# A change to a kernel

A Trainium2 kernel in raw Bass. Each change is traced through the code before it is run; then its result is given, and at the end why.

## The inputs

The reference program's inputs, by name, type and shape:

~~~text
L0_attn_x: float32 [16, 256, 128]
L0_attn_W_el: float32 [128, 24]
L0_attn_b_el: float32 [24]
L0_attn_W_le: float32 [24, 128]
L0_attn_b_le: float32 [128]
L0_ffn_router_w: float32 [64, 128]
L0_ffn_e_bias: float32 [64]
L0_ffn_Wg: float32 [64, 128, 64]
L0_ffn_Wu: float32 [64, 128, 64]
L0_ffn_Wd: float32 [64, 64, 128]
L0_ffn_SWg: float32 [128, 128]
L0_ffn_SWu: float32 [128, 128]
L0_ffn_SWd: float32 [128, 128]
~~~

## The kernel

This version passes the check below. Parts that the changes do not touch are left out, as marked.

~~~python
from contextlib import ExitStack
import concourse.bass as bass
from concourse import mybir
ALU = mybir.AluOpType
ACT = mybir.ActivationFunctionType
AX = mybir.AxisListType
F32 = mybir.dt.float32
F32R = mybir.dt.float32r
BF16 = mybir.dt.bfloat16
I32 = mybir.dt.int32
P = 128
D = 128
CODE = 24
CHECK = 12
NE = 64
NG = 8
GE = NE // NG
TOPG = 4
DI = 64
PAIR = 2
NPAIR = NE // PAIR
SCALE = 2.5
LN_EPS = 1e-5
FD_EPS = 1e-10
SCALES = (2, 4, 8, 16, 32)
BIG = 3.0e38
SIG_HALF = 2.0 ** -24
BIT = 16
C_IDENT = 0
C_DFT = 128
C_HB = 256
C_WB = 384
C_IOTA = 576
C_KA = 640
C_KA2 = 641
C_EIDX = 642
C_ONE = 643
C_LX = 644
C_NRM = 649
C_NEGT = 654
C_PAT = 655
NCONST = 656
K_FOLD = 0
K_TRI = 128
K_LEVEL_OF = 256
K_LEVEL = 310
K_LATER = 339
K_ID = 371
K_CODE = 403
K_PACK = 404
K_UP = 408
NSORT = 536
FIRST = ((0, 1), (0, 1), (0, 1), (0, 1))
SECOND = ((2, 3, 4), (2, 3, 4), (2, 3, 4), (2, 3, 4))
PA = 5
LV = NPAIR - PA + 1
X_COEF = D + 4
XW = X_COEF + NE
NS = 4
def recurrent_block_kernel(nc, x, const, sort_const, w_el, wle_pad, bel_col, router_t, e_bias, wgu, wd, shared, out):
    T = x.shape[0]
    NT = T // P
    NCH = 4
    CT = NT // NCH
    RT = NT // 2
    QT = NT // 4
    BLK = 512
    TB = BLK // P
    NB = T // BLK
    HB = NB // 2
    SEG = 2 * BLK
    ST = SEG // P
    LAG = 3
    x_rows = x.rearrange("(p j) e -> p (j e)", j=NT)
    out_rows = out.rearrange("(p j) e -> p (j e)", j=NT)
    coef_dram = nc.dram_tensor("coef_by_expert", [NE, T], F32).ap()
    rows_dram = nc.dram_tensor("rows_sorted", [T, XW], F32).ap()
    rank_dram = nc.dram_tensor("coef_by_rank_sorted", [NE + PAIR, T], F32).ap()
    moe_dram = nc.dram_tensor("moe_rows", [T, D], F32).ap()
    moe_rows = moe_dram.rearrange("(p j) e -> p (j e)", j=NT)
    with ExitStack() as ctx:
        def sb(name, shape, dt=F32):
            return ctx.enter_context(nc.sbuf_tensor(name, shape, dt))
        def sem(name):
            return ctx.enter_context(nc.semaphore(name))
        gu_ps = ctx.enter_context(nc.psum_tensor("gu_ps", [P, 4, BLK], F32))
        y_ps = ctx.enter_context(nc.psum_tensor("y_ps", [P, 4, BLK], F32))
        def shared_place(tensors):
            with ExitStack() as until:
                return [until.enter_context(nc.sbuf_tensor(n, s, dt)) for n, s, dt in tensors]
        (x_sb,) = shared_place([("x_sb", [P, NT * D], F32)])
        xs_h = [sb(f"xs_h{b}", [P, SEG], F32R) for b in range(2)]
        xs_l = [sb(f"xs_l{b}", [P, SEG], F32R) for b in range(2)]
        masked = x_sb[:, 0:RT * NE].rearrange("p (t e) -> p t e", e=NE)
        taken = x_sb[:, RT * NE:2 * RT * NE].rearrange("p (t e) -> p t e", e=NE)
        blk = x_sb[0:1, 2 * RT * NE:2 * RT * NE + SCALES[-1] ** 2]
        n_b, n_g = NE - PAIR * PA, LV + 1
        level_of = x_sb[:, 0:NT * n_b].rearrange("p (j r) -> p j r", r=n_b)
        picked = x_sb[:, 0:NT * LV].rearrange("p (j b) -> p j b", b=LV)
        reach = x_sb[:, NT * n_b:NT * (n_b + n_g)].rearrange("p (j b) -> p j b", b=n_g)
        ahead = x_sb[:, NT * (n_b + n_g):NT * (n_b + n_g + NT)].rearrange("p (j i) -> p j i", i=NT)
        cst = sb("cst", [P, NCONST])
        srt = sb("srt", [P, NSORT])
        wel_sb = sb("wel_sb", [P, CODE])
        bel_sb = sb("bel_sb", [P, 1])
        bel_t = sb("bel_t", [P, 1])
        rt_sb = sb("rt_sb", [P, NE])
        eb_sb = sb("eb_sb", [P, NE])
        bn6 = sb("bn6", [P, NT, 6])
        mv = sb("mv", [P, NT, 2])
        std = sb("std", [P, NT])
        rstd = sb("rstd", [P, NT])
        xc = sb("xc", [P, NT, XW])
        xh = sb("xh", [P, T], F32R)
        xl = sb("xl", [P, T], F32R)
        flat = xc[:, :, :].rearrange("p j e -> p (j e)")
        xr = [flat[:, b * ST * X_COEF:(b + 1) * ST * X_COEF].rearrange("p (t e) -> p t e", e=X_COEF) for b in range(2)]
        xr_coef = [flat[:, 2 * ST * X_COEF + b * ST * NE:2 * ST * X_COEF + (b + 1) * ST * NE] for b in range(2)]
        yr = flat[:, 2 * ST * XW:2 * ST * XW + SEG]
        moe_back = flat[:, 0:T]
        gt = [flat[:, T + b * BLK:T + (b + 1) * BLK] for b in range(2)]
        nmr = sb("nmr", [P, NT])
        ext = sb("ext", [P, 2, NT])
        mm2 = sb("mm2", [P, 2])
        mmr = sb("mmr", [P, 2])
        den = sb("den", [1, 2])
        sums = sb("sums", [1, 8])
        mean = sb("mean", [1, 8])
        cnt = sb("cnt", [1, 8])
        lns = sb("lns", [1, 8])
        dimc = sb("dimc", [P, 2])
        ang = sb("ang", [P, 16])
        cel = sb("cel", [P, CODE])
        hb_bf = sb("hb_bf", [P, P], BF16)
# ... lines 135 to 198 left out
        WP = 3 * D
# ... lines 200 to 297 left out
        coef_s_ready = sem("coef_s_ready")
        coef_s_out = sem("coef_s_out")
        xs_h_ready = sem("xs_h_ready")
        xs_ready = sem("xs_ready")
        ids_ready = sem("ids_ready")
        misc_full = sem("misc_full")
        raw_a_in = [sem(f"raw_a_in{b}") for b in range(2)]
        wa_h_ready = sem("wa_h_ready")
        wa_l_ready = sem("wa_l_ready")
        cb_a_in = [sem(f"cb_a_in{b}") for b in range(3)]
        raw_gu_in = [sem(f"raw_gu_in{b}") for b in range(2)]
        raw_wd_in = [sem(f"raw_wd_in{b}") for b in range(2)]
        gu_h_ready = sem("gu_h_ready")
        gu_l_ready = sem("gu_l_ready")
        wd_h_ready = sem("wd_h_ready")
        wd_l_ready = sem("wd_l_ready")
        cb_s_in = [sem(f"cb_s_in{b}") for b in range(2)]
        gu_ready = sem("gu_ready")
        silu_ready = sem("silu_ready")
        sgc_ready = sem("sgc_ready")
        h_ready = sem("h_ready")
        hh_ready = sem("hh_ready")
        hl_ready = sem("hl_ready")
        down_done = sem("down_done")
        y_free = sem("y_free")
        yr_ready = [sem(f"yr_ready{b}") for b in range(2)]
        yr_out = [sem(f"yr_out{b}") for b in range(2)]
        x_again = sem("x_again")
        moe_in = [sem(f"moe_in{s}") for s in range(NS)]
        summed = sem("summed")
        sum_ready = sem("sum_ready")
        gate_ready = sem("gate_ready")
        gs_ready = sem("gs_ready")
        res_ready = sem("res_ready")
        res_out = [sem(f"res_out{i}") for i in range(4)]
        block = ctx.enter_context(nc.Block())
        listing = y_ps[:, 3, :]
        extremes_t = y_ps[0:1, 0, 0:2 * P].rearrange("p (i n) -> p i n", i=2)
        S_BANK = (2, 3, 0, 1, 0, 1, 2, 3)
        g_bank = gu_ps[:, 0, :]
        misc = gu_ps[:, 3, :]
        def y_bank(b):
            return gu_ps[:, 1 + b, :]
        def u_bank(q):
            return y_ps[:, q, :]
        RANK_BANK = (gu_ps[:, 1, :], gu_ps[:, 2, :], gu_ps[:, 3, :], y_ps[:, 2, :])
        def tile(buf, j):
            return buf[:, j * D:(j + 1) * D]
        def xn_tile(j):
            return xc[:, j, 0:D]
        def columns(s, b):
            return slice(s * SEG + b * BLK, s * SEG + (b + 1) * BLK)
        def block_columns(k):
            return slice(k * BLK, (k + 1) * BLK)
        first_units = [(s, b, p) for s in range(NS) for p in (None, *FIRST[s]) for b in range(2)]
        second_units = [(s, b, p) for s in range(NS) for p in SECOND[s] for b in range(2)]
        N1, N2 = len(first_units), len(second_units)
        begin_1 = [first_units.index((s, 0, None)) for s in range(NS)] + [N1]
        begin_2 = [second_units.index((s, 0, SECOND[s][0])) for s in range(NS)] + [N2]
        cb_uses = [(1, s, p) for s in range(NS) for p in FIRST[s]] + [(2, s, p) for s in range(NS) for p in SECOND[s]]
        cb_use = {what: a for a, what in enumerate(cb_uses)}
        n_uses_1 = sum(len(FIRST[s]) for s in range(NS))
        def weigher(n):
            if first_units[n][2] is None:
                return None
            return "pool" if n < 4 or n >= N1 - 2 else "dve"
        def weighed(n):
            return sum(weigher(i) == "pool" for i in range(n + 1))
        BEHIND = N1 - weighed(N1 - 1)
        LAST_DVE = 8
        turns = [("coef", 0), ("x", 0, 0), ("x", 0, 1)]
        for s in range(NS):
            if s + 1 < NS:
                turns += [("coef", s + 1), ("x", s + 1, 0), ("x", s + 1, 1)]
            if s > 0:
                turns += [("y", s - 1, 0), ("y", s - 1, 1)]
        turns += [("y", NS - 1, 0), ("y", NS - 1, 1)]
        for k in range(0, NB, 2):
            turns += [("add", k), ("add", k + 1), ("back", k), ("back", k + 1)]
        turn = {what: i for i, what in enumerate(turns)}
        ADD_AT = (12, 13, 16, 17, 21, 22)
        BACK_AT = (14, 15, 19, 20)
        def segments(eng):
            packed = eng.value_load(depths[0:1, 0:1], min_val=0, max_val=32 ** NS - 1)
            doubles = [eng.snap(packed // 32 ** s % 32 // 2 + 1, min_val=1, max_val=16) for s in range(NS)]
            first = [N1]
            for s in range(NS):
                first.append(eng.snap(doubles[s] * 4 + first[s], min_val=N1 + 4, max_val=N1 + 4 * 16 * (s + 1)))
            return first, doubles
        def later_doubles(eng, first, doubles, body):
            with eng.Fori(1, 17, 4) as begin:
                with eng.If(begin < doubles):
                    with eng.Fori(begin, begin + 4) as i:
                        with eng.If(i < doubles):
                            body(eng.snap(i * 4 + first, min_val=N1 + 4, max_val=N1 + 4 * 80))
        @block.sync
        def _(sp):
            w = TB * D
            for g in range(NB):
                sp.dma_start(x_sb[:, g * w:(g + 1) * w], x_rows[:, g * w:(g + 1) * w]).then_inc(x_in[g], 16)
                if g == 5:
                    sp.dma_start(cst[:, :], const).then_inc(cst_in, 16)
                    sp.dma_start(rt_sb[:, :], router_t).then_inc(rt_in, 16)
            for dst, src in ((wel_sb, w_el), (wle_sb, wle_pad), (bel_sb, bel_col), (sraw, shared)):
                sp.dma_start(dst[:, :], src).then_inc(small_in, 16)
            sp.dma_start(eb_sb[:, :], e_bias.to_broadcast([P, NE])).then_inc(small_in, 16)
            sp.dma_start(srt[:, :], sort_const).then_inc(srt_in, 16)
            sp.wait_ge(zero_ready, 1)
            sp.dma_start(rank_dram[NE:NE + PAIR, :].rearrange("r (q n) -> (r q) n", n=NE), zeros[:, :])\
              .then_inc(zero_rows_out, 16)
            by_tile = coef_dram.rearrange("e (c t a p) -> e c t a p", c=NCH, a=2, p=P)
            for c in range(NCH):
                sp.wait_ge(coeft_ready, c + 1)
                for a in range(2):
                    sp.dma_start(by_tile[:, c, :, a, :],
                                 coef_t[a * NE:(a + 1) * NE, c, :].rearrange("e (t p) -> e t p", p=P)
                                 ).then_inc(coeft_out[c], 16)
            sp.wait_ge(order_ready, 1)
            def experts(k):
                both = sp.value_load(order[0:1, k:k + 1], min_val=0, max_val=NE * NE - 1)
                return [sp.snap(both % NE, min_val=0, max_val=NE - 1), sp.snap(both // NE, min_val=0, max_val=NE - 1)]
            def load_a_weights(i, chosen):
                to = raw_a[i % 2]
                gate_up = to[:, 0:2 * D].rearrange("p (what m i) -> p m what i", what=2, m=PAIR)
                for m, e in enumerate(chosen):
                    pick = bass.ds(e, 1)
                    sp.dma_start(gate_up[:, m], wgu[pick].rearrange("a h w i -> (a h) w i")).then_inc(raw_a_in[i % 2], 16)
                    sp.dma_start(to[m * DI:(m + 1) * DI, 2 * D:3 * D],
                                 wd[pick].rearrange("a i h -> (a i) h")).then_inc(raw_a_in[i % 2], 16)
            def load_a_coefs(a, chosen, s):
                for m, e in enumerate(chosen):
                    sp.dma_start(cb_a[a % 3][m * DI:(m + 1) * DI, :],
                                 coef_dram[bass.ds(e, 1), s * SEG:(s + 1) * SEG].to_broadcast([DI, SEG])
                                 ).then_inc(cb_a_in[a % 3], 16)
            def load_gate_up(chosen, b):
                for m, e in enumerate(chosen):
                    sp.dma_start(raw_gu[b][:, m * D:(m + 1) * D],
                                 wgu[bass.ds(e, 1)].rearrange("a h w i -> (a h) (w i)")).then_inc(raw_gu_in[b], 16)
            def load_down(chosen, b):
                for m, e in enumerate(chosen):
                    sp.dma_start(raw_wd[b][m:P:PAIR, :],
                                 wd[bass.ds(e, 1)].rearrange("a i h -> (a i) h")).then_inc(raw_wd_in[b], 16)
            def load_s_coefs(s, j):
                k = PA + j
                sp.dma_start(cb_s[j % 2],
                             rank_dram[PAIR * k:PAIR * (k + 1), s * SEG:(s + 1) * SEG].unsqueeze(0)
                             .to_broadcast([DI, PAIR, SEG])).then_inc(cb_s_in[j % 2], 16)
            def first_done(a):
                _, s, p = cb_uses[a]
                return first_units.index((s, 1, p)) + 1
            def coefs_of_use(a):
                _, s, p = cb_uses[a]
                if a >= 3:
                    sp.wait_ge(h_ready, first_done(a - 3))
                load_a_coefs(a, chosen[p], s)
            chosen = [experts(0)]
            load_a_weights(0, chosen[0])
            for c in range(NCH):
                sp.wait_ge(coeft_out[c], 32)
            coefs_of_use(0)
            chosen.append(experts(1))
            load_a_weights(1, chosen[1])
# ... lines 460 to 479 left out
            def load_segment(s):
                if s >= 2:
                    sp.wait_ge(ids_ready, s - 1)
                rows = rows_dram[s * SEG:(s + 1) * SEG].rearrange("(p t) e -> p t e", t=ST)
                sp.dma_start(xr_coef[s % 2].rearrange("p (t e) -> p t e", e=NE), rows[:, :, X_COEF:XW]
                             ).then_inc(xr_in[s % 2], 16)
                sp.dma_start(xr[s % 2], rows[:, :, 0:X_COEF]).then_inc(xr_in[s % 2], 16)
            def store_coefs(s):
                sp.wait_ge(coef_s_ready, s + 1)
                for a in range(2):
                    sp.dma_start(rank_by_tile[:, s, :, a, :],
                                 coef_s[a * NE:(a + 1) * NE, :].rearrange("r (i p) -> r i p", p=P)).then_inc(coef_s_out, 16)
# ... lines 492 to 498 left out
            def segment(s):
                n0 = first[s]
                def use(j):
                    if s > 0 or j >= 2:
                        sp.wait_ge(sgc_ready, n0 + (2 * j - BEHIND - 2))
                    load_s_coefs(s, j)
                def use_down(j, chosen):
                    if s > 0 or j >= 2:
                        sp.wait_ge(wd_l_ready, n0 + (2 * j - N1 - 2))
                    load_down(chosen, j % 2)
                def gate_up(j, chosen):
                    if s > 0 or j >= 2:
                        sp.wait_ge(gu_l_ready, n0 + (2 * j - N1 - 2))
                    load_gate_up(chosen, j % 2)
                def double(i, even):
                    if s > 0 or i > 0:
                        odd = experts(PA + 2 * i + 1)
                        gate_up(2 * i + 1, odd)
                    else:
                        odd = second
                    if i == 0:
# ... lines 520 to 525 left out
                    if 2 * i + 2 < NPAIR - PA:
# ... lines 527 to 532 left out
                        with sp.Else():
                            gate_up(2 * i + 2, begin)
                            use(2 * i + 1)
                            use_down(2 * i + 1, odd)
                    else:
                        gate_up(2 * i + 2, begin)
                        use(2 * i + 1)
                        use_down(2 * i + 1, odd)
                double(0, begin)
            for s in range(NS):
# ... lines 543 to 547 left out
                segment(s)
            end = first[NS]
            sp.wait_ge(gu_l_ready, end - N1)
            load_gate_up(second, 1)
            def later_b_coefs(p):
                _, s, i = cb_uses[n_uses_1 + p]
                done = 2 * (p - 3) + 2
                if done <= LAST_DVE:
                    sp.wait_ge(h_ready, end + done)
                else:
                    sp.wait_ge(sgc_ready, end + (done - LAST_DVE - BEHIND))
                load_a_coefs(n_uses_1 + p, chosen[i], s)
            def store(k):
                sp.wait_ge(res_ready, k + 1)
                sp.dma_start(out_rows[:, block_columns(k)], res[k % 4]).then_inc(res_out[k % 4], 16)
            later_b_coefs(3)
            sp.wait_ge(gu_ready, 2 * end)
            for k in range(NB):
                sp.dma_start(x_sb[:, block_columns(k)], x_rows[:, block_columns(k)]).then_inc(x_again, 16)
# ... lines 567 to 581 left out
        def _(pe):
            def mm3(out_ap, lhs, rhs, start=True):
                (lh, ll), (rh, rl) = lhs, rhs
                pe.matmul(out_ap, ll, rh, start=start, stop=False, skip_group_check=True)
                pe.matmul(out_ap, lh, rl, start=False, stop=False, skip_group_check=True)
                return pe.matmul(out_ap, lh, rh, start=False, stop=True, skip_group_check=True)
            pe.wait_ge(cst_in, 16)
            def transposes(g):
                pe.wait_ge(xn_dve_ready, g + 1)
                pe.wait_ge(xn_act_ready, g + 1)
                if g >= 4:
                    pe.wait_ge(xfull_ready, g - 3)
                for t in range(TB):
                    last = pe.transpose(gu_ps[:, g % 4, t * P:(t + 1) * P], xn_tile(g * TB + t), ident)
                last.then_inc(xt_ready, 1)
            def logits(g):
                pe.wait_ge(xl_ready, g + 1)
                if g == 0:
                    pe.wait_ge(rt_l_ready, 1)
                for t in range(TB):
                    j = g * TB + t
                    at = j % CT * NE
                    last = mm3(y_ps[:, j // CT, at:at + NE], (tile(xh, j), tile(xl, j)), (rt_h[:, :], rt_l[:, :]))
                last.then_inc(logit_ready, 1)
# ... lines 606 to 625 left out
            def turn_coefs(c):
                pe.wait_ge(score_ready, c + 1)
                for t in range(CT // 2):
                    j = c * CT + 2 * t
                    last = pe.transpose(y_ps[:, c, t * P:(t + 1) * P],
                                        coef[:, j:j + 2, :].rearrange("p t e -> p (t e)"), ident)
                last.then_inc(coeft_ps_ready, 1)
# ... lines 633 to 657 left out
            def count_uses():
                pe.wait_ge(coeft_ready, NCH)
                pe.wait_ge(srt_in, 16)
                for c in range(NCH):
                    last = pe.matmul(listing[:, 0:1], srt[:, K_FOLD:K_FOLD + P], uses[:, c:c + 1], start=(c == 0),
                                     stop=(c == NCH - 1))
                last.then_inc(used_ps_ready, 1)
            def spread_keys():
                pe.wait_ge(key_ready, 1)
                pe.transpose(listing[:, NE:2 * NE], ukey[0:NE, 0:1].to_broadcast([NE, P]), ident[0:NE, 0:NE])\
                  .then_inc(row_ready, 1)
            def list_experts():
                pe.wait_ge(place_ready, 1)
                pe.matmul(listing[0:1, 2 * NE:3 * NE], cst[0:NE, C_EIDX:C_EIDX + 1], place[0:NE, 0:NE],
                          start=True, stop=True).then_inc(order_ps_ready, 1)
            def rank_coefs(c):
                for t in range(CT // 2):
                    last = pe.matmul(RANK_BANK[c][:, t * P:(t + 1) * P], coef_t[:, c, t * P:(t + 1) * P], place[:, :],
                                     start=True, stop=True)
                last.then_inc(by_rank_ps_ready, 1)
            pe.wait_ge(circ_l_ready, 1)
            pe.wait_ge(wle_l_ready, 1)
            def filtered(g):
                at = slice(g * BLK, (g + 1) * BLK)
                if g == 2:
                    pe.wait_ge(pat_ready, 2)
                if 4 <= g < 6:
                    pe.wait_ge(s_ready, g - 1)
                mm3(gu_ps[:, S_BANK[g], :], (circ_h[:, :], circ_l[:, :]), (xh[:, at], xl[:, at]))
            def decoded(g):
                q, c = g // 2, g % 2
                o = gu_ps[:, S_BANK[g], :]
                if g < 2:
                    pe.wait_ge(corr_ready, c + 1)
                cc = corr[:, c * BLK:(c + 1) * BLK]
                pe.matmul(o, wle_l[:, q * D:(q + 1) * D], cc, start=False, stop=False, skip_group_check=True)
                pe.matmul(o, wle_h[:, q * D:(q + 1) * D], cc, start=False, stop=True,
                          skip_group_check=True).then_inc(s_ps_ready, 1)
# ... lines 696 to 714 left out
            def parts(h, l):
                return (h[:, 0:2 * D], l[:, 0:2 * D]), (h[:, 2 * D:3 * D], l[:, 2 * D:3 * D])
            SHARED = parts(sw_h, sw_l)
            A = [parts(wa_h[i], wa_l[i]) for i in range(3)]
            GU = [(gu_h[b], gu_l[b]) for b in range(2)]
            WD = [(wd_h[b][:, :], wd_l[b][:, :]) for b in range(2)]
            def gate_up(n, w, moving, at, q):
                if not (isinstance(n, int) and n == 0):
                    pe.wait_ge(silu_ready, n)
                (wh, wl), (mh, ml) = w, moving
                for what, to in ((0, g_bank), (1, u_bank(q))):
                    mine = slice(what * D, (what + 1) * D)
                    mm3(to, (wh[:, mine], wl[:, mine]), (mh[:, at], ml[:, at])).then_inc(gu_ready, 1)
            def down(n, w, q, b, first_of=None):
                pe.wait_ge(hl_ready, n + 1)
                if first_of and first_of > 2 * NS:
                    pe.wait_ge(summed, 2 * (first_of - 2 * NS) + b - 1)
                elif first_of:
                    pe.wait_ge(y_free, 2 * first_of + b - 1)
                mm3(y_bank(b), w, (hh[q], hl[q]), start=first_of is not None).then_inc(down_done, 1)
            def to_misc(what):
# ... lines 736 to 744 left out
                elif kind == "add":
                    pe.wait_ge(sum_ready, i + 1)
                else:
                    pe.wait_ge(res_ready, i + 1)
            def turn_segment_coefs(s):
                pe.wait_ge(xr_in[s % 2], 32 * (s // 2 + 1))
                to_misc(("coef", s))
                for i in range(TB):
                    last = pe.transpose(misc[:, i * P:(i + 1) * P],
                                        xr_coef[s % 2][:, i * 2 * NE:(i + 1) * 2 * NE], ident)
                last.then_inc(misc_full, 1)
            def turn_segment(s, b):
                to_misc(("x", s, b))
                for t in range(TB):
                    last = pe.transpose(misc[:, t * P:(t + 1) * P], xr[s % 2][:, b * TB + t, 0:D], ident)
                last.then_inc(misc_full, 1)
            def turn_sorted_sums(s, b):
                to_misc(("y", s, b))
                pe.wait_ge(y_free, 2 * (NS + s) + b + 1)
                for t in range(TB):
                    at = (b * TB + t) * P
                    last = pe.transpose(misc[:, t * P:(t + 1) * P], yb[:, at:at + P], ident)
                last.then_inc(misc_full, 1)
            def turn_moe(k):
                to_misc(("add", k))
                pe.wait_ge(moe_in[k // 2], 32)
                for t in range(TB):
                    last = pe.transpose(misc[:, t * P:(t + 1) * P], tile(moe_back, k * TB + t), ident)
                last.then_inc(misc_full, 1)
            def turn_back(k):
                to_misc(("back", k))
                pe.wait_ge(gs_ready, k + 1)
                for t in range(TB):
                    last = pe.transpose(misc[:, t * P:(t + 1) * P], gt[k % 2][:, t * P:(t + 1) * P], ident)
                last.then_inc(misc_full, 1)
            def totals():
                pe.wait_ge(reach_ready, 1)
                pe.matmul(misc[0:1, 32:32 + n_g], cst[:, C_ONE:C_ONE + 1], in_row[:, :], start=True, stop=True)
                pe.matmul(misc[:, 0:LV], srt[:, K_TRI:K_TRI + P], in_row[:, 0:LV], start=True, stop=False)
                pe.matmul(misc[:, 0:LV], srt[:, K_UP:K_UP + P], in_row[:, 1:n_g], start=False, stop=True)\
                  .then_inc(totals_ready, 1)
            whole = (xh, xl)
            def set_of(p):
                return SHARED if p is None else A[p % 3]
            pe.wait_ge(sw_l_ready, 1)
            for n, (s, b, p) in enumerate(first_units):
                if n == 2:
                    pe.wait_ge(by_rank_ready, NCH)
                elif n == 3:
                    pe.wait_ge(order_ready, 1)
                if p is not None and b == 0:
                    pe.wait_ge(wa_l_ready, p + 1)
                gate_up(n, set_of(p)[0], whole, columns(s, b), n % 4)
                if n == 2:
                    totals()
                if n >= LAG:
                    o, ob, op = first_units[n - LAG]
                    down(n - LAG, set_of(op)[1], (n - LAG) % 4, ob, o if op is None else None)
            pe.wait_ge(depth_ready, 1)
            first, doubles = segments(pe)
            turn_segment_coefs(0)
            turn_segment(0, 0)
            turn_segment(0, 1)
            def double(n, s, before, extra, begins=None):
                moving = (xs_h[s % 2], xs_l[s % 2])
                at = [slice(b * BLK, (b + 1) * BLK) for b in range(2)]
                if begins is not None:
                    pe.wait_ge(xs_ready, 2 * s + 1)
                pe.wait_ge(gu_l_ready, n - (N1 - 2))
                gate_up(n, GU[0], moving, at[0], 0)
                down(n - 3, before[0], 1, 1)
                extra(0)
                if begins is not None:
                    pe.wait_ge(xs_ready, 2 * s + 2)
                gate_up(n + 1, GU[0], moving, at[1], 1)
                if before is RING:
                    pe.wait_ge(wd_l_ready, n - N1)
                down(n - 2, before[1], 2, 0)
                extra(1)
                pe.wait_ge(gu_l_ready, n - (N1 - 4))
                gate_up(n + 2, GU[1], moving, at[0], 2)
                down(n - 1, before[2], 3, 1)
                extra(2)
                gate_up(n + 3, GU[1], moving, at[1], 3)
                pe.wait_ge(wd_l_ready, n - (N1 - 2))
                down(n, WD[0], 0, 0, begins)
                if begins is not None:
                    pe.wait_ge(y_free, 2 * begins)
                    pe.matmul(y_bank(1), zero_w[:, :], xs_h[s % 2][:, at[0]], start=True, stop=True)
                extra(3)
            RING = (WD[0], WD[1], WD[1])
            def later(n, s):
                double(n, s, RING, lambda u: None)
            def segment(s):
                def extra(u):
                    if u == 0 and s + 1 < NS:
                        turn_segment_coefs(s + 1)
                    elif u in (1, 2) and s + 1 < NS:
                        turn_segment(s + 1, u - 1)
                    elif u == 3 and s > 0:
                        turn_sorted_sums(s - 1, 0)
                last_of_first = tuple(set_of(p)[1] for _, _, p in first_units[-LAG:])
                double(first[s], s, RING if s > 0 else last_of_first, extra, NS + s)
                later_doubles(pe, first[s], doubles[s], lambda n: later(n, s))
                if s > 0:
                    turn_sorted_sums(s - 1, 1)
            for s in range(NS):
                segment(s)
            end = first[NS]
            for u, (s, b, p) in enumerate(second_units):
                if b == 0:
                    pe.wait_ge(wa_l_ready, p + 1)
                gate_up(end + u, set_of(p)[0], whole, columns(s, b), u % 4)
                if u < LAG:
                    if u == 1:
                        pe.wait_ge(wd_l_ready, end - N1)
                    down(end + (u - LAG), RING[u], u + 1, (u + 1) % 2)
                else:
                    o, ob, op = second_units[u - LAG]
                    down(end + (u - LAG), set_of(op)[1], (u - LAG) % 4, ob, 2 * NS + o if op == SECOND[o][0] else None)
                if u in (3, 4):
                    turn_sorted_sums(NS - 1, u - 3)
                elif u in ADD_AT:
                    turn_moe(ADD_AT.index(u))
                elif u in BACK_AT:
                    turn_back(BACK_AT.index(u))
            for i in range(LAG):
                u = N2 - LAG + i
                down(end + u, set_of(second_units[u][2])[1], u % 4, u % 2)
                if len(BACK_AT) + i < len(ADD_AT):
                    turn_back(len(BACK_AT) + i)
            for k in range(len(ADD_AT), NB, 2):
                turn_moe(k)
                turn_moe(k + 1)
                turn_back(k)
                turn_back(k + 1)
        @block.scalar
        def _(act):
            steps = [0]
            def then(ins):
                steps[0] += 1
                ins.then_inc(act_step, 1)
                act.wait_ge(act_step, steps[0])
            def deviation(r):
                act.wait_ge(var_ready, r + 1)
                act.activation(std[:, r * RT:(r + 1) * RT], mv[:, r * RT:(r + 1) * RT, 1], ACT.Sqrt)\
                   .then_inc(std_ready, 1)
            def normalise(r):
                act.wait_ge(rstd_ready, r + 1)
                for g in range(r * HB, (r + 1) * HB):
                    for j in (g * TB + 2, g * TB + 3):
                        last = act.activation(xn_tile(j), tile(x_sb, j), ACT.Identity, bias=nmr[:, j:j + 1],
                                              scale=rstd[:, j:j + 1])
                    last.then_inc(xn_act_ready, 1)
            def high_x(g):
                act.wait_ge(xt_ready, g + 1)
                at = slice(g * BLK, (g + 1) * BLK)
                act.activation(xh[:, at], gu_ps[:, g % 4, :], ACT.Copy).then_inc(xh_ready, 1)
                act.activation(s_t[:, at], gu_ps[:, g % 4, :], ACT.Copy).then_inc(xfull_ready, 1)
            def sigmoids(c):
                act.wait_ge(logit_ready, 2 * c + 2)
                act.activation(score[:, c * CT:(c + 1) * CT, :].rearrange("p t e -> p (t e)"), y_ps[:, c, :],
                               ACT.Sigmoid).then_inc(score_ready, 1)
            deviation(0)
            normalise(0)
            act.wait_ge(rt_in, 16)
            act.activation(rt_h[:, :], rt_sb[:, :], ACT.Copy).then_inc(rt_h_ready, 1)
            high_x(0)
            high_x(1)
            deviation(1)
            high_x(2)
            high_x(3)
            normalise(1)
            for c in range(2):
                sigmoids(c)
            for g in range(4, NB):
                high_x(g)
            act.wait_ge(blk_ready, 1)
            for i, sc in enumerate(SCALES):
                last = act.activation(beside[i], blk[0:1, 0:sc * sc], ACT.Copy,
                                      accum_out=sums[0:1, i:i + 1])
            last.then_inc(sums_ready, 1)
            act.wait_ge(cnt_ready, 1)
            act.activation(lns[0:1, 0:5], cnt[0:1, 0:5], ACT.Ln).then_inc(ln_ready, 1)
            for c in range(2, NCH):
                sigmoids(c)
            act.wait_ge(small_in, 80)
            act.activation(wle_h[:, :], wle_sb[:, :], ACT.Copy).then_inc(wle_h_ready, 1)
            act.activation(sw_h[:, :], sraw[:, :], ACT.Copy).then_inc(sw_h_ready, 1)
            act.wait_ge(dim_ps_ready, 1)
            act.activation(dimc[:, 0:1], gu_ps[:, 3, 0:1], ACT.Copy).then_inc(dimc_ready, 1)
            act.wait_ge(ang_ready, 1)
            act.activation(ang[:, 6:8], ang[:, 4:6], ACT.Sin).then_inc(sin_ready, 1)
            act.activation(warm[:, :], cst[:, C_ONE:C_ONE + 1], ACT.Silu)
            act.wait_ge(circ_ps_ready, 1)
            act.activation(circ[:, :], gu_ps[:, 3, 128:256], ACT.Copy).then_inc(circ_ready, 1)
            act.wait_ge(circ_ready, 1)
            act.activation(circ_h[:, :], circ[:, :], ACT.Copy).then_inc(circ_h_ready, 1)
            act.wait_ge(cel_ps_ready, 1)
            act.wait_ge(zero_ready, 1)
            act.activation(cel[:, :], gu_ps[:, 3, 256:256 + CODE], ACT.Copy).then_inc(cel_ready, 1)
            for q in range(4):
                last = act.activation(cel_h[:, q, 32 * q:32 * q + CODE], gu_ps[:, 3, 256:256 + CODE], ACT.Copy)
            last.then_inc(cel_h_ready, 1)
            def copy_coefs(c):
                act.wait_ge(coeft_ps_ready, c + 1)
                act.activation(coef_t[:, c, :], y_ps[:, c, :], ACT.Copy, accum_out=uses[:, c:c + 1])\
                   .then_inc(coeft_ready, 1)
            act.wait_ge(bel_ready, 1)
# ... lines 954 to 981 left out
            def split_a(i, to):
                act.wait_ge(raw_a_in[i % 2], 64 * (i // 2 + 1))
                act.activation(wa_h[to][:, :], raw_a[i % 2][:, :], ACT.Copy).then_inc(wa_h_ready, 1)
            def split_gate_up(n, b):
                act.wait_ge(raw_gu_in[b], n * 8 - (8 * (N1 + 2 * b) - 64))
                act.wait_ge(gu_ready, n * 2 + 4)
                act.activation(gu_h[b][:, :].rearrange("p (w i m) -> p w i m", w=2, m=PAIR),
                               raw_gu[b][:, :].rearrange("p (m w i) -> p w i m", w=2, m=PAIR), ACT.Copy)\
                   .then_inc(gu_h_ready, 2)
            def split_down(n, b):
                act.wait_ge(raw_wd_in[b], n * 8 - (8 * (N1 + 2 * b) - 32))
                act.wait_ge(down_done, n - 2)
                act.activation(wd_h[b][:, :], raw_wd[b][:, :], ACT.Copy).then_inc(wd_h_ready, 2)
            def silu(n, b):
                act.wait_ge(gu_ready, n * 2 + 1)
                act.activation(sg[b], g_bank, ACT.Silu).then_inc(silu_ready, 1)
            def high(n, q):
                if not isinstance(n, int) or n >= 4:
                    act.wait_ge(down_done, n - 3)
                act.wait_ge(h_ready, n + 1)
                act.activation(hh[q], u_bank(q), ACT.Copy).then_inc(hh_ready, 1)
            def keep_sums(s, b, n):
                act.wait_ge(down_done, n + 1)
                if s > NS and b == 0:
                    act.wait_ge(misc_full, turn[("y", s - NS - 1, 1)] + 1)
                to = y_a[:, columns(s, b)] if s < NS else yb[:, b * BLK:(b + 1) * BLK]
                act.activation(to, y_bank(b), ACT.Copy).then_inc(y_free, 1)
            def copy_segment_coefs(s):
                act.wait_ge(misc_full, turn[("coef", s)] + 1)
                if s > 0:
                    act.wait_ge(coef_s_out, 32 * s)
                act.activation(coef_s[:, :], misc, ACT.Copy).then_inc(coef_s_ready, 1)
            def high_segment(s, b):
                act.wait_ge(misc_full, turn[("x", s, b)] + 1)
                act.activation(xs_h[s % 2][:, b * BLK:(b + 1) * BLK], misc, ACT.Copy).then_inc(xs_h_ready, 1)
            for n in range(N1):
                s, b, p = first_units[n]
                m = n - begin_1[s]
                if n >= 2:
                    if weigher(n - 2) == "pool":
                        act.wait_ge(sgc_ready, weighed(n - 2))
                    else:
                        act.wait_ge(h_ready, n - 1)
                silu(n, b)
# ... lines 1026 to 1072 left out
            def segment(s):
                def extra(u):
                    if s + 1 < NS:
                        if u == 0:
                            copy_segment_coefs(s + 1)
                        else:
                            high_segment(s + 1, u - 1)
                double(first[s], extra, lambda b: keep_sums(NS + s - 1, b, first[s] + (b - 2)))
# ... lines 1081 to 1085 left out
            for s in range(NS):
                segment(s)
            end = first[NS]
            def turned_sums(b):
                act.wait_ge(misc_full, turn[("y", NS - 1, b)] + 1)
                act.wait_ge(yr_out[b], 64 * (NS - 1))
                act.activation(yr[:, b * BLK:(b + 1) * BLK], misc, ACT.Copy).then_inc(yr_ready[b], 1)
            def activate(k):
                act.wait_ge(sum_ready, k + 1)
                act.activation(gt[k % 2], gt[k % 2], ACT.Silu).then_inc(gate_ready, 1)
            for u in range(N2):
                if u < 2:
                    act.wait_ge(sgc_ready, end + (u - BEHIND - 1))
                elif u - 2 < LAST_DVE:
                    act.wait_ge(h_ready, end + (u - 1))
                else:
                    act.wait_ge(sgc_ready, end + (u - 1 - LAST_DVE - BEHIND))
                silu(end + u, u % 2)
                if u in (2, 3):
                    keep_sums(2 * NS - 1, u - 2, end + (u - 4))
                high(end + (u - 1), (u - 1) % 4)
                if u in (3, 4):
                    turned_sums(u - 3)
                if u - 1 in ADD_AT:
                    activate(ADD_AT.index(u - 1))
            high(end + (N2 - 1), (N2 - 1) % 4)
            for k in range(len(ADD_AT), NB):
                activate(k)
        @block.vector
        def _(dve):
            steps = [0]
            def then(ins):
                steps[0] += 1
                ins.then_inc(dve_step, 1)
                dve.wait_ge(dve_step, steps[0])
            def stats(r):
                for g in range(r * HB, (r + 1) * HB):
                    dve.wait_ge(x_in[g], 16)
                    for j in range(g * TB, (g + 1) * TB):
                        last = dve.bn_stats(bn6[:, j, :], tile(x_sb, j))
                return last
            def variance(r):
                for j in range(r * RT, (r + 1) * RT):
                    last = dve.bn_aggr(mv[:, j, :], bn6[:, j, :])
                then(last)
                cs = slice(r * RT, (r + 1) * RT)
                dve.tensor_scalar(mv[:, cs, 1], mv[:, cs, 1], LN_EPS, None, ALU.add).then_inc(var_ready, 1)
            def extremes(c):
                v = x_sb[:, c * CT * D:(c + 1) * CT * D].rearrange("p (t d) -> p t d", d=D)
                dve.tensor_reduce(ext[:, 0, c * CT:(c + 1) * CT], v, AX.X, ALU.max)
                return dve.tensor_reduce(ext[:, 1, c * CT:(c + 1) * CT], v, AX.X, ALU.min)
# ... lines 1137 to 1170 left out
            def spread():
                dve.wait_ge(mm_turned, 1)
                then(dve.tensor_reduce(mmr[0:1, :], extremes_t, AX.X, ALU.max))
                then(dve.tensor_scalar(den[0:1, 0:1], mmr[0:1, 0:1], mmr[0:1, 1:2], FD_EPS, ALU.add, ALU.add))
                dve.reciprocal(den[0:1, 1:2], den[0:1, 0:1]).then_inc(den_ready, 1)
            def counts():
                dve.wait_ge(sums_ready, 1)
                then(dve.tensor_tensor(mean[0:1, 0:5], sums[0:1, 0:5], cst[0:1, C_NRM:C_NRM + 5], ALU.mult))
                for i, sc in enumerate(SCALES):
                    last = dve.tensor_scalar(beside[i], blk[0:1, 0:sc * sc], mean[0:1, i:i + 1], None,
                                             ALU.is_gt, ALU.add, accum_out=cnt[0:1, i:i + 1])
                then(last)
                dve.tensor_scalar(cnt[0:1, 0:5], cnt[0:1, 0:5], 1.0, None, ALU.max).then_inc(cnt_ready, 1)
            dve.wait_ge(zero_ready, 1)
            for r in range(2):
# ... lines 1186 to 1228 left out
                if r == 0:
                    last.then_inc(winv_ready, 1)
                else:
                    then(last)
                    for c in range(2):
# ... lines 1234 to 1254 left out
            def times_up(n, b, q, by):
                dve.wait_ge(gu_ready, n * 2 + 2)
                dve.tensor_tensor(u_bank(q), u_bank(q), by, ALU.mult).then_inc(h_ready, 1)
            def weigh_here(n, b, cb):
                dve.wait_ge(silu_ready, n + 1)
                then(dve.tensor_tensor(sgc[b], sg[b], cb[:, b * BLK:(b + 1) * BLK], ALU.mult))
            def low(n, q):
                dve.wait_ge(hh_ready, n + 1)
                dve.tensor_tensor(hl[q], u_bank(q), hh[q].bitcast(F32), ALU.subtract).then_inc(hl_ready, 1)
            def first_pass(n):
# ... lines 1265 to 1268 left out
                elif by == "pool":
                    dve.wait_ge(sgc_ready, weighed(n))
                else:
                    a = cb_use[1, s, p]
                    if b == 0:
                        dve.wait_ge(cb_a_in[a % 3], 32 * (a // 3 + 1))
                    weigh_here(n, b, cb_a[a % 3])
                times_up(n, b, n % 4, sg[b] if by is None else sgc[b])
                if n >= 1:
                    low(n - 1, (n - 1) % 4)
            def level_row(at, n):
                return srt[:, at:at + n].unsqueeze(1).to_broadcast([P, NT, n])
# ... lines 1281 to 1313 left out
            def low_gate_up(n, b):
                dve.wait_ge(gu_h_ready, n - (N1 - 6))
                dve.tensor_tensor(gu_l[b][:, :].rearrange("p (w i m) -> p w i m", w=2, m=PAIR),
                                  raw_gu[b][:, :].rearrange("p (m w i) -> p w i m", w=2, m=PAIR),
                                  gu_h[b][:, :].rearrange("p (w i m) -> p w i m", w=2, m=PAIR).bitcast(F32), ALU.subtract)\
                   .then_inc(gu_l_ready, 2)
            def low_down(n, b):
                dve.wait_ge(wd_h_ready, n - (N1 - 2))
                dve.tensor_tensor(wd_l[b][:, :], raw_wd[b][:, :], wd_h[b][:, :].bitcast(F32), ALU.subtract)\
                   .then_inc(wd_l_ready, 2)
            def low_segment(s, b):
                dve.wait_ge(xs_h_ready, 2 * s + b + 1)
                at = slice(b * BLK, (b + 1) * BLK)
                dve.tensor_tensor(xs_l[s % 2][:, at], misc, xs_h[s % 2][:, at].bitcast(F32), ALU.subtract)\
                   .then_inc(xs_ready, 1)
                if b == 1:
                    dve.tensor_copy(ids[:, s * ST:(s + 1) * ST], xr[s % 2][:, :, D]).then_inc(ids_ready, 1)
            def turned_sums(s, b):
                dve.wait_ge(misc_full, turn[("y", s, b)] + 1)
                if s > 0:
                    dve.wait_ge(yr_out[b], 64 * s)
                dve.tensor_copy(yr[:, b * BLK:(b + 1) * BLK], misc).then_inc(yr_ready[b], 1)
# ... lines 1336 to 1342 left out
            def double(n, extra):
                for u in range(4):
                    dve.wait_ge(sgc_ready, n + (u + 1 - BEHIND))
                    times_up(n + u, u % 2, u, sgc[u % 2])
                    low(n + (u - 1), (u - 1) % 4)
                    if u % 2 == 0:
                        low_down(n + u, u // 2)
                    else:
                        low_gate_up(n + (u - 1), u // 2)
                    extra(u)
            def low_a(i, to):
                dve.wait_ge(wa_h_ready, i + 1)
                dve.tensor_tensor(wa_l[to][:, :], raw_a[i % 2][:, :], wa_h[to][:, :].bitcast(F32), ALU.subtract)\
                   .then_inc(wa_l_ready, 1)
            def segment(s):
                def extra(u):
                    if u in (1, 2) and s + 1 < NS:
                        low_segment(s + 1, u - 1)
                    elif u == 3 and s > 0:
                        turned_sums(s - 1, 0)
# ... lines 1363 to 1369 left out
            for s in range(NS):
                segment(s)
            end = first[NS]
            def add_sums(s, b):
                at = columns(s, b)
                dve.wait_ge(down_done, end + (begin_2[s + 1] - 1 + b))
                dve.tensor_tensor(y_a[:, at], y_bank(b), y_a[:, at], ALU.add).then_inc(summed, 1)
            def add_moe(k):
                dve.wait_ge(misc_full, turn[("add", k)] + 1)
                dve.wait_ge(summed, k + 1)
                dve.tensor_tensor(gt[k % 2], misc, y_a[:, block_columns(k)], ALU.add).then_inc(sum_ready, 1)
            def add_input(k):
                dve.wait_ge(misc_full, turn[("back", k)] + 1)
                if k >= 4:
                    dve.wait_ge(res_out[k % 4], 16)
                dve.tensor_tensor(res[k % 4], misc, x_sb[:, block_columns(k)], ALU.add).then_inc(res_ready, 1)
            for u in range(N2):
                s, b, p = second_units[u]
                m = u - begin_2[s]
                if u < LAST_DVE:
                    a = n_uses_1 + u // 2
                    if u % 2 == 0:
                        dve.wait_ge(cb_a_in[a % 3], 32 * (a // 3 + 1))
                    weigh_here(end + u, u % 2, cb_a[a % 3])
                else:
                    dve.wait_ge(sgc_ready, end + (u + 1 - LAST_DVE - BEHIND))
                times_up(end + u, u % 2, u % 4, sgc[u % 2])
                low(end + (u - 1), (u - 1) % 4)
                if s > 0 and m in (1, 2):
                    add_sums(s - 1, m - 1)
                if u in ADD_AT:
                    add_moe(ADD_AT.index(u))
                elif u in BACK_AT:
                    if u == BACK_AT[0]:
                        dve.wait_ge(x_again, 16 * NB)
                    add_input(BACK_AT.index(u))
            low(end + (N2 - 1), (N2 - 1) % 4)
            if len(BACK_AT) < len(ADD_AT):
                add_input(len(BACK_AT))
            add_sums(NS - 1, 0)
            if len(BACK_AT) < len(ADD_AT):
                add_input(len(BACK_AT) + 1)
            add_sums(NS - 1, 1)
            for k in range(len(ADD_AT), NB, 2):
                add_moe(k)
                add_moe(k + 1)
# ... lines 1416 to 1418 left out
        def _(pool):
            steps = [0]
            def then(ins):
                steps[0] += 1
                ins.then_inc(pool_step, 1)
                pool.wait_ge(pool_step, steps[0])
# ... lines 1425 to 1434 left out
            def low_x(g):
                at = slice(g * BLK, (g + 1) * BLK)
                pool.wait_ge(xh_ready, g + 1)
                pool.wait_ge(xfull_ready, g + 1)
                pool.tensor_tensor(xl[:, at], s_t[:, at], xh[:, at].bitcast(F32), ALU.subtract)\
                    .then_inc(xl_ready, 1)
# ... lines 1441 to 1447 left out
            def bias_scores(r):
                pool.wait_ge(score_ready, 2 * (r + 1))
                at = slice(r * RT, (r + 1) * RT)
                pool.tensor_tensor(sfc[:, at, :], score[:, at, :], eb_sb[:, :].unsqueeze(1).to_broadcast([P, RT, NE]),
                                   ALU.add).then_inc(sfc_ready, 1)
# ... lines 1453 to 1504 left out
            def low_a(i, to):
                pool.wait_ge(wa_h_ready, i + 1)
                pool.tensor_tensor(wa_l[to][:, :], raw_a[i % 2][:, :], wa_h[to][:, :].bitcast(F32), ALU.subtract)\
                    .then_inc(wa_l_ready, 1)
            def weigh(n, b, cb):
                if not isinstance(n, int) or n >= 2:
                    pool.wait_ge(h_ready, n - 1)
                pool.wait_ge(silu_ready, n + 1)
                pool.tensor_tensor(sgc[b], sg[b], cb[:, b * BLK:(b + 1) * BLK], ALU.mult).then_inc(sgc_ready, 1)
            pool.wait_ge(srt_in, 16)
            then(pool.tensor_copy(xc[:, :, D:X_COEF], srt[:, K_ID:K_ID + NT].unsqueeze(2).to_broadcast([P, NT, X_COEF - D])))
            def first_pass(n):
                s, b, p = first_units[n]
                a = cb_use[1, s, p]
                if b == 0:
                    pool.wait_ge(cb_a_in[a % 3], 32 * (a // 3 + 1))
                weigh(n, b, cb_a[a % 3])
# ... lines 1522 to 1534 left out
            def scatter(s, t):
                b = t // TB
                if t % TB == 0:
                    pool.wait_ge(yr_ready[b], s + 1)
                col = s * ST + t
                pool.indirect_dma_start(moe_dram, bass.IndirectOffsetOnAxis(ids[:, col:col + 1], 0), tile(yr, t), None)\
                    .then_inc(yr_out[b], 16)
            def double(n, extra):
                for u in range(4):
                    if u % 2 == 0:
                        pool.wait_ge(cb_s_in[u // 2], n * 4 - (4 * N1 - 16))
                    weigh(n + u, u % 2, cb_s[u // 2])
                    extra(u)
            for s in range(NS):
                def spread(u):
                    if s >= 2:
                        scatter(s - 2, 2 * u)
                        scatter(s - 2, 2 * u + 1)
                double(first[s], spread)
                later_doubles(pool, first[s], doubles[s], lambda n: double(n, lambda u: None))
            end = first[NS]
            for u in range(LAST_DVE):
                s = NS - 2 + u // 4
                scatter(s, u % 4 * 2)
                scatter(s, u % 4 * 2 + 1)
            def scale_code(k):
                pool.wait_ge(gate_ready, k + 1)
                pool.tensor_tensor(gt[k % 2], gt[k % 2], s_t[:, block_columns(k)], ALU.mult).then_inc(gs_ready, 1)
            for u in range(LAST_DVE, N2):
                a = n_uses_1 + u // 2
                if u % 2 == 0:
                    pool.wait_ge(cb_a_in[a % 3], 32 * (a // 3 + 1))
                weigh(end + u, u % 2, cb_a[a % 3])
                if u - 1 in ADD_AT:
                    scale_code(ADD_AT.index(u - 1))
            for k in range(len(ADD_AT), NB):
                scale_code(k)
def _constants():
# ... lines 1573 to 1617 left out
def kernel(L0_attn_x, L0_attn_W_el, L0_attn_b_el, L0_attn_W_le, L0_attn_b_le, L0_ffn_router_w, L0_ffn_e_bias,
# ... lines 1619 to 1644 left out
    args = {n: nc.dram_tensor(f"in_{n}", a.shape, mybir.dt.from_np(a.dtype), kind="ExternalInput").ap()
            for n, a in arrays.items()}
    out = nc.dram_tensor("out_y", arrays["x"].shape, F32, kind="ExternalOutput").ap()
# ... lines 1648 to 1651 left out
~~~

## The check

Each version is built for the chip and then run in the instruction-level simulator with its race detector on. The run must end, and the outputs must be finite and agree with the reference within bounds. A version can fail by a data race, a semaphore race, a deadlock, NaN or inf, wrong values, a read of memory that it has not written, or a refusal by the build. The simulator fills memory that was never written with NaN and refuses most reads of bytes that still belong to an earlier tile. The race detector takes semaphore waits and drains, with what follows from them, as order. Queue order serves between TensorE's matmuls and transposes, except in the row-tile case below; on another engine it does not order a compute instruction's write after an earlier compute instruction's read, whatever the distance. It also counts as data races, when nothing orders them, two engines on one PSUM bank and 32-partition quadrant, reads included; two matmuls from different row tiles of one tiling mode into one bank and quadrant; and two Pool instructions in which different Q7 cores both read or both write the same 16 partitions, the cores being counted from each operand's start partition. A wait on an engine's compute instruction covers its earlier compute instructions. Most reads of SBUF or PSUM bytes last written under another tensor's name are refused, padding included.

## Change 1, to the kernel above

~~~diff
--- before.py
+++ after.py
@@ -50,8 +50,8 @@
 K_PACK = 404
 K_UP = 408
 NSORT = 536
-FIRST = ((0, 1), (0, 1), (0, 1), (0, 1))
-SECOND = ((2, 3, 4), (2, 3, 4), (2, 3, 4), (2, 3, 4))
+FIRST = ((0, 1), (0, 1), (0, 1, 2), (0, 1, 2))
+SECOND = ((2, 3, 4), (2, 3, 4), (3, 4), (3, 4))
 PA = 5
 LV = NPAIR - PA + 1
 X_COEF = D + 4
@@ -375,8 +375,8 @@
         for k in range(0, NB, 2):
             turns += [("add", k), ("add", k + 1), ("back", k), ("back", k + 1)]
         turn = {what: i for i, what in enumerate(turns)}
-        ADD_AT = (12, 13, 16, 17, 21, 22)
-        BACK_AT = (14, 15, 19, 20)
+        ADD_AT = (12, 13, 17, 18)
+        BACK_AT = (15, 16)
         def segments(eng):
             packed = eng.value_load(depths[0:1, 0:1], min_val=0, max_val=32 ** NS - 1)
             doubles = [eng.snap(packed // 32 ** s % 32 // 2 + 1, min_val=1, max_val=16) for s in range(NS)]
~~~

### Trace

1. The diff, hunk by hunk.
- `FIRST`/`SECOND`: expert pair 2 moves from the second pass to the first for segments 2 and 3. This touches `first_units`, `second_units`, N1, N2, BEHIND, `cb_uses`, the cb_a slots, the wa sets, and every count built on N1.
- `ADD_AT`/`BACK_AT`: these move turns on the `misc` bank, and with them gt, res, sum_ready, gs_ready and res_ready.
- No tensor, size or semaphore is added.

2. Coverage and sizes. Segments 0 and 1 take (0,1)+(2,3,4), and segments 2 and 3 take (0,1,2)+(3,4), so each pair is applied once. N1 = 6+6+8+8 = 28 (was 24) and N2 = 6+6+4+4 = 20. begin_1 = [0,6,12,20,28] and begin_2 = [0,6,12,16,20]. n_uses_1 = 10.

3. Does bank rotation survive? `double` on the PE fixes q = 0..3 and calls `down(n - 3, before[0], 1, 1)`. 28 % 4 = 0 and (28-3) % 4 = 1, so hh/hl slots line up. `last_of_first` is computed from units 25, 26, 27, giving A[1], A[2], A[2], with b = 1, 0, 1 as the literals need.

4. Semaphore offsets. `weigher` gives pool for 2, 3, 26, 27, so BEHIND = 24. Before ring unit n = 28 the DVE waits sgc_ready ≥ 28+1-24 = 5, the first ring weighing. ACT waits raw_gu_in[0] ≥ 28*8-(224-64) = 64 and gu_l_ready starts at 28-26 = 2. All carry N1. The snap bounds carry it too.

5. cb_a slots. Second-pass uses are 10..19. `later_b_coefs(3)` loads a = 13 into slot 1, last read by use 10 (units 0 and 1). done = 2, and it waits h_ready ≥ end+2. p = 9 gives done = 14, waiting sgc_ready ≥ end+14-8-24. The count at ring end is 4+(end-28) = end-24, plus 6 pool weighings, so it matches. In the first pass, use 6 (segment 2, pair 2) goes to slot 0 after `first_done(3)`.

6. Pair 2 in the first pass. Its first unit is 18, where the PE waits wa_l_ready ≥ 3. Are load, split and low half of pair 2 issued before ACT and DVE need unit 18? The SP lines 460-479, the ACT first-pass lines and the low_a calls are left out. Set 2 holds pair 2 in both passes, so it is not overwritten by pair 3 (set 0) or 4 (set 1). Set 0's last gate_up is unit 23 and set 1's last down is unit 25, completed in the ring. Printed lines give no conflict; the placement of the split remains open.

7. y_bank sums in the second pass. DVE `add_sums` runs at u = 7,8; 13,14; 17,18, then in the tail. Segment 1: down 12 (PE u = 15) waits summed ≥ 3. The DVE gives 3 at u = 13 after down_done ≥ end+11, i.e. down 10 at PE u = 13. Segment 3: down 16 at PE u = 19 waits 5, given at DVE u = 17 after down 14 at PE u = 17. Down 17 in the tail waits 6, given at u = 18 after down 15 at PE u = 18. No cycle.

8. Misc order. This equals `turns`, and the DVE consumes in the same order.

9. Is back0 at 15 reachable? The DVE adds k = 0,1 at 12,13, ACT `activate` at u = 13,14, and Pool `scale_code` at u = 13,14; gs_ready 1 and 2 precede PE 15 and 16. back1 waits res_ready 1, posted by DVE u = 15. add2 waits res_ready 2 from DVE u = 16, whose back1 was issued at PE u = 16. DVE u = 17 does `add_sums(2,0)`, needing down 14, which the PE issues before `turn_moe(2)`. add3 waits sum_ready 3. Add_moe(2),(3) need summed 3,4, met at u = 14.

10. Tail. `scale_code(2)`,(3) fall at Pool u = 18,19, inside N2 = 20, and `activate` likewise. DVE: add_input(2), add_sums(3,0) on down 18, add_input(3), add_sums(3,1) on down 19. PE back3 follows down 18 and waits res_ready 3, already given. Then add_moe(4) needs summed 5. The chain closes.

11. gt reuse: add2 writes gt[0] only after misc_full of add2, which follows back0's transpose on the PE; the Trainium skill states matmuls complete in program order. The x_sb reload still waits gu_ready ≥ 2*end, past the last ring `gate_up` read of xs_h/xs_l.

12. Forecast. The printed code derives its offsets from N1, N2 and the begin lists, and the new turn tuples fit a 20-unit second pass. The riskiest new access is the PE's read of set 2 at unit 18, closed by `pe.wait_ge(wa_l_ready, p + 1)`. A hang there, should the unprinted split of pair 2 come late, is the main remaining risk. A pass is expected.

Verdict before the run: it passes the check (chance of passing: 72 in 100).

### Result

The version failed with a data race.

~~~text
PsumBankConflict: PSUM bank conflict (core 0): PE WRITE(gu_ps) and the earlier DVE READ(gu_ps) both use PSUM bank 2, partitions 0-31, and nothing orders them: the earlier instruction is DVE instruction #597 and engine PE is only synchronized with DVE instructions through #596.
Prior Instruction I-10881 : DVE TensorTensor wait:S[down_done]>=R[DVE_tmp_10837] out=[dt.float32@y_a_set+2560:[[4096, 128], [1, 512]]] in=[dt.float32@gu_ps_set+1024:[[2048, 128], [1, 512]], dt.float32@y_a_set+2560:[[4096, 128], [1, 512]]] op=AluOpType.add  update:S[summed]++1
Current Instruction I-7713 :  PE Matmult wait:S[hl_ready]>=R[PE_tmp_7679] out=[dt.float32@gu_ps_set+1024:[[2048, 128], [1, 512]]] in=[dt.float32r@hh_all_set+512:[[2048, 128], [1, 512]], dt.float32r@wa_l0_set+256:[[384, 128], [1, 128]]] start_tensor_calc=False stop_tensor_calc=False tile_size=(128, 128) tile_position=(0, 0) 
~~~

## Trying a fix

The message sets `add_sums(2, 1)`, the DVE read of `y_bank(1)` and columns 2560, before a PE down into that bank. The write takes `hh[1]` and set 0 without start: unit 17 (segment 3, pair 3, b = 1). Its `hl_ready` wait covers `low(17)`, #596; `add_sums(2, 1)` follows as #597. `SECOND[3] = (3, 4)` starts segment 3 at unit 16, and N2 - LAG = 17, so unit 17 falls in the tail loop. That loop passes no `first_of`: neither the wait for `summed` 6 nor start. With six units per segment the tail held no first unit. Step 7 claimed the wait wrongly. A wait alone would keep segment 2's sums in the bank, so the tail call must pass `first_of` by the main loop's rule.

~~~diff
--- before.py
+++ after.py
@@ -871,5 +871,6 @@
             for i in range(LAG):
                 u = N2 - LAG + i
-                down(end + u, set_of(second_units[u][2])[1], u % 4, u % 2)
+                o, ob, op = second_units[u]
+                down(end + u, set_of(op)[1], u % 4, ob, 2 * NS + o if op == SECOND[o][0] else None)
                 if len(BACK_AT) + i < len(ADD_AT):
                     turn_back(len(BACK_AT) + i)
~~~

Unit 17 now waits for `summed` 6 and starts a fresh sum; units 18 and 19 still accumulate. The new wait cannot close a cycle: `add_sums(2, 1)` at DVE u = 18 needs down 15, issued at PE u = 18, before the tail. The printed tail order of turns, `add_input` and `add_sums` then closes. What remains is unprinted: the SP loads and stores and the last DVE lines, with two more `add`/`back` rounds after the loop than before. Chance of passing: 85 in 100.

The patched version passed the check.

The run confirms the added order and start for unit 17, and that the longer tail also ends with right outputs; the patched version was not run on a chip. The patch cures the fault and keeps the whole change; units 18 and 19 get no new wait. A latent twin is `down(n - 3, before[0], 1, 1)`, which would run a first unit's down without its wait or its start, adding to segment 2's sums, if `FIRST[3]` held only one pair.

## Why change 1 failed

Two engines may not use one PSUM bank and partition quadrant without an order between them; the check states this rule. A chip can meet the fault too: the Trainium skill's PSUM page describes two such accesses at the same time as a hardware error with wrong data. Even if they do not meet in time, a matmul without `first_mm` adds where the bits are set, so unit 17 would add to segment 2's sums. Before the change, segment 3's first downs, 18 and 19, ran in the loop, and the tail began at unit 21.

The trace in hindsight. Step 7 went wrong. It wrote "Down 17 in the tail waits 6", taking the loop's rule `2 * NS + o if op == SECOND[o][0] else None` to hold in the tail as well. The printed tail call had four arguments, and `first_of=None` is the default. Reading that call with N2 - LAG = 17 against `begin_2[3]` + 1 = 17 shows the fault before any run. The patched version makes step 7's sentence true.

Step 7 also calls down 12 "Segment 1"; it opens segment 2, though its `summed` ≥ 3 is right. Step 10's "already given" does not follow: the DVE issues `add_input(2)` after `low` of unit 19, while down 18 waits only for `low` of unit 18. That wait can still be met, so no fault comes of it. Step 12 expects a pass and names the unprinted split of pair 2 as the main risk; the fault lay in the printed tail call, whose offset does come from N2 but which passes no `first_of`.

To carry over. When a change shortens the last segment of a lagged pipeline, list which units drain in the tail, and check that the tail call carries the same wait and accumulation start as the loop call for any first unit among them.
